# A change to a kernel

A Trainium2 kernel in raw Bass. Each change is traced through the code before it is run; then its result is given, and at the end why.

## The inputs

From the reference program:

~~~python
kernel_name = 'mk_xattn_ffn_d2_seqx_r4_f63f3b'
~~~

The reference program's inputs, by name, type and shape:

~~~text
x: float32 [32, 128, 256]
ctx_1024: float32 [32, 128, 256]
L0_xattn_Wq: float32 [256, 256]
L0_xattn_bq: float32 [256]
L0_xattn_Wk: float32 [256, 256]
L0_xattn_bk: float32 [256]
L0_xattn_Wv: float32 [256, 256]
L0_xattn_bv: float32 [256]
L0_xattn_Wo: float32 [256, 256]
L0_xattn_bo: float32 [256]
L0_ffn_w_freq_real: float32 [256, 256]
L0_ffn_w_freq_imag: float32 [256, 256]
L0_ffn_bias: float32 [256]
L1_xattn_w_qk: float32 [256, 512]
L1_xattn_b_qk: float32 [512]
L1_xattn_w_value: float32 [256, 256]
L1_xattn_b_value: float32 [256]
L1_xattn_w_off: float32 [256, 128]
L1_xattn_b_off: float32 [128]
L1_xattn_w_attw: float32 [256, 64]
L1_xattn_b_attw: float32 [64]
L1_xattn_w_out: float32 [256, 256]
L1_xattn_b_out: float32 [256]
L1_ffn_w_gate: float32 [768, 256]
L1_ffn_w_up: float32 [768, 256]
L1_ffn_w_down: float32 [256, 768]
~~~

## The kernel

This version passes the check below. Parts that the changes do not touch are left out, as marked.

~~~python
from contextlib import ExitStack
import numpy as np
import concourse.bass as bass
from concourse import mybir
F32 = mybir.dt.float32
BF16 = mybir.dt.bfloat16
I16 = mybir.dt.int16
U32 = mybir.dt.uint32
ALU = mybir.AluOpType
ACT = mybir.ActivationFunctionType
AX = mybir.AxisListType
B, L, D = 32, 128, 256
H, DH = 16, 16
DC = D // 128
NP = 4
TOPK = 4
I = 768
IC = I // 128
WBLK = 32
QUAD = 4
NQ = B // QUAD
# ... lines 22 to 29 left out
MAGIC = 1.5 * 2.0 ** 23
QMAX = 32767.0
WMAX = 7.0
def constants():
# ... lines 34 to 65 left out
    mask = np.zeros((QUAD, H, D + QUAD), np.float32)
    for h in range(H):
        mask[:, h, h * DH:(h + 1) * DH] = 1
    for b in range(QUAD):
        mask[b, :, D + b] = 1
    mask = mask.reshape(QUAD * H, D + QUAD)
# ... lines 72 to 83 left out
def staggered(engine, n, steps):
    lag = max(k for k, _ in steps)
    head = lag + 2 + (lag % 2)
    turns = max(0, (n - head) // 2)
    def tick(t, parity, peeled):
        for k, step in steps:
            if not peeled or 0 <= t - k < n:
                step(t - k, (parity - k) % 2)
    for t in range(head):
        tick(t, t % 2, True)
    if turns:
        with engine.Fori(0, turns) as i:
            for u in range(2):
                tick(i * 2 + (head + u), u, False)
    for t in range(head + 2 * turns, n + lag):
        tick(t, t % 2, True)
def late(b, k):
    return not isinstance(b, int) or b >= k
def at(b, n=1):
    return bass.ds(b, n) if not isinstance(b, int) else slice(b, b + n)
def build(nc, x, ctx_in, wq, wk, wv, wo, bq, bk, bv, bo, wfr, wfi, bf, wval, bval, woff, boff,
# ... lines 105 to 108 left out
    with ExitStack() as ctx:
        def sem(name):
            return ctx.enter_context(nc.semaphore(name))
        def sb(name, shape, dt=F32, scope=ctx):
            return scope.enter_context(nc.sbuf_tensor(name, shape, dt))
        bank = [ctx.enter_context(nc.psum_tensor(f"bank{i}", [128, 512], F32)) for i in range(8)]
# ... lines 115 to 120 left out
        sampling = ExitStack()
        down_a = sb("down_a", [128, 2, QUAD * L], F32, sampling)
        sampling.close()
        edge_place = ExitStack()
        w63 = sb("w63", [128, B * H], F32, edge_place)
        edge_place.close()
        xn = sb("xn", [128, 2, D])
        tr_sb = sb("tr_sb", [128, 2, DC, 128])
        peak = sb("peak", [128, 5, 64])
        unit = sb("unit", [128, 8, 8])
# ... lines 131 to 150 stand in the diff
        idn16 = sb("idn16", [128, 128], BF16)
        mask = sb("mask", [QUAD * H, D + QUAD])
        col = sb("col", [128, 129])
        refy, iota = col[:, 0:1], col[:, 1:129]
        bias3 = sb("bias3", [3, NBIAS], BF16)
        after0 = ExitStack()
        sel_place = ExitStack()
        sel_f = sb("sel_f", [ROWS, PT // 2, 2, 128], F32, sel_place)
        sel_place.close()
        parts_place = ExitStack()
        parts = sb("parts", [128, GRP * HB, 3, 2 * PT], BF16, parts_place)
        parts_place.close()
        vz = sb("vz", [128, 2, QUAD, D], F32, after0)
        attT = sb("attT", [128, DC, QUAD * L], F32, after0)
        after0.close()
# ... lines 166 to 170 left out
        lay0 = ExitStack()
        c_sb = sb("c_sb", [128, B, D], F32, lay0)
        split = ExitStack()
# ... lines 174 to 176 left out
        split.close()
        vhat = sb("vhat", [128, B, D], F32, lay0)
        cst = sb("cst", [128, 2, D], F32, lay0)
        fold_place = ExitStack()
        pqT = sb("pqT", [128, 2, DC, D], F32, fold_place)
        fold_place.close()
# ... lines 183 to 187 left out
        setup = ExitStack()
# ... lines 189 to 192 left out
        setup.close()
# ... lines 194 to 205 left out
        lay0.close()
        lay1 = ExitStack()
        ctx_place = ExitStack()
        rows = sb("rows", [ROWS, HB, NQ, QUAD * L], BF16, ctx_place)
        ctx_place.close()
        sb("ctx_keep", [128, B, D], F32, lay1)
        v_sb = sb("v_sb", [128, B, D], F32, lay1)
        v63 = sb("v63", [QUAD * H, NQ, D], F32, lay1)
        w63T = sb("w63T", [QUAD * H, NQ, L], F32, lay1)
        sel = sb("sel", [ROWS, PT // 2, 2, 128], BF16, lay1)
        weigh = ExitStack()
        turn = ExitStack()
        cdup = sb("cdup", [128, 2, DC, 128], F32, turn)
        cst1 = sb("cst1", [128, 2, D], F32, turn)
        turn.close()
# ... lines 221 to 225 left out
        weigh.close()
        sample = ExitStack()
        v63m = sb("v63m", [QUAD * H, D], F32, sample)
        w63m = sb("w63m", [QUAD * H, QUAD, L], F32, sample)
        hat = sb("hat", [128, 4, QUAD * L], F32, sample)
        down_b = sb("down_b", [128, 2, QUAD * L], F32, sample)
        down = [down_a[:, 0, :], down_a[:, 1, :], down_b[:, 0, :], down_b[:, 1, :]]
        sample.close()
        lay1.close()
# ... lines 235 to 245 left out
        proj_done, q_copied, v_copied = sem("proj_done"), sem("q_copied"), sem("v_copied")
        prod_done, sab_done = sem("prod_done"), sem("sab_done")
        corr_done, corr_copied, dve_b = sem("corr_done"), sem("corr_copied"), sem("dve_b")
        d4_ready, exp4_done, wrow_done = sem("d4_ready"), sem("exp4_done"), sem("wrow_done")
        wtr_done, wcol_done, what_mm, what_done = sem("wtr_done"), sem("wcol_done"), sem("what_mm"), sem("what_done")
        pa_done, pb_done, inv_done, oT_copied = sem("pa_done"), sem("pb_done"), sem("inv_done"), sem("oT_copied")
        wo_done, x1_done = sem("wo_done"), sem("x1_done")
        xn2_ready, tr2_done, tr2_copied, mm2_done, x2_done = (
# ... lines 254 to 270 stand in the diff
        wstep, logit_ready, exp_done = sem("wstep"), sem("logit_ready"), sem("exp_done")
        ccx_ready, w63_ready = sem("ccx_ready"), sem("w63_ready")
        load_sel, sel_ready = sem("load_sel"), sem("sel_ready")
        parts_turned, w63_turned, hi_done, res_done, mid_done, lo_done, w63_kept = (
            sem("parts_turned"), sem("w63_turned"), sem("hi_done"), sem("res_done"), sem("mid_done"), sem("lo_done"), sem("w63_kept"))
        rows_kept = [sem("rows_kept_act"), sem("rows_kept_dve")]
        edge_ready, edge_used = sem("edge_ready"), sem("edge_used")
# ... lines 278 to 281 left out
        def at_seq(b):
            return bass.ds(b * L, L) if not isinstance(b, int) else slice(b * L, (b + 1) * L)
        def at_tokens(t):
            return bass.ds(t * QUAD * L, QUAD * L) if not isinstance(t, int) else slice(t * QUAD * L, (t + 1) * QUAD * L)
        def at_piece(t):
            return bass.ds(t * 256, 256) if not isinstance(t, int) else slice(t * 256, (t + 1) * 256)
        def xnorm_sb(b):
            first = (IC * B * L - B * D) + b * D
            return wide[:].rearrange("p c t -> p (c t)")[:, slice(first, first + D) if isinstance(b, int) else bass.ds(first, D)]
        ccx_blocks = ccx[:].rearrange("p b (n k t) -> p (b n) k t", n=HB, k=2)
        ccx_rows = ccx[:].rearrange("p b (n r) -> p (b n) r", n=HB)
        def keep_rows(engine, g, u):
            engine.wait_ge(parts_turned, g * 2 + u + 1)
            for n in range(HB):
                out_rows = rows[:, n, at(g * 2 + u), :].rearrange("p o t -> p (o t)")
                if u == 0:
                    nc.scalar.activation(out_rows, bank[n][0:ROWS, :], ACT.Copy).then_inc(rows_kept[0], 1)
# ... lines 299 to 301 left out
        XL = B // 8
        @block.sync
        def _(sp):
            for i in range(8):
                sp.dma_start(x_sb[:, i * XL:(i + 1) * XL, :], xr[:, i * XL:(i + 1) * XL, :]).then_inc(load_x[i], 16)
            for i in range(8):
                sp.dma_start(c_sb[:, i * XL:(i + 1) * XL, :], cr[:, i * XL:(i + 1) * XL, :]).then_inc(load_ctx[i], 16)
# ... lines 309 to 319 stand in the diff
            sp.wait_ge(stored, 16 * 8)
        @block.gpsimd
        def _(pool):
            nc.gpsimd.memset(half[:], -0.5).then_inc(half_set, 1)
            pool.wait_ge(load_b, 16 * len(BIASES))
            split3 = [bpart[:, k, :] for k in range(3)]
            nc.gpsimd.tensor_copy(split3[0], brow[:]).then_inc(bias_split, 1)
            pool.wait_ge(bias_split, 1)
            nc.gpsimd.tensor_tensor(bres[:], brow[:], split3[0], ALU.subtract).then_inc(bias_split, 1)
# ... lines 329 to 331 left out
            nc.gpsimd.tensor_tensor(split3[2], bres[:], split3[1], ALU.subtract).then_inc(bias_split, 1)
# ... lines 333 to 343 left out
            def stage_ctx(b, s):
                if isinstance(b, int):
                    pool.wait_ge(load_ctx[b // XL], 16)
                if late(b, 2):
                    pool.wait_ge(ft_done, b - 1)
                nc.gpsimd.tensor_copy(cst[:, s, :], c_sb[:, at(b), :]).then_inc(ctx_staged, 1)
            for i in range(8):
                pool.wait_ge(load_ctx[i], 16)
            staggered(pool, B, [(0, stage_ctx)])
            def product_b(b, s):
                if late(b, 2):
                    pool.wait_ge(inv_done, b - 1)
                nc.gpsimd.tensor_tensor(
                    ab[:, s, 1, :].rearrange("p (h d) -> p h d", h=H),
                    vhat[:, at(b), :].rearrange("p o (h d) -> p (o h) d", h=H),
                    what[:, 1, at(b * H, H)].unsqueeze(2).broadcast_to([128, H, DH]),
                    ALU.mult).then_inc(pb_done, 1)
            pool.wait_ge(what_done, 2)
            staggered(pool, B, [(0, product_b)])
            rstd_pow(2)
            rstd_pow(3)
            def stage_ctx1(b, s):
                if late(b, 2):
                    pool.wait_ge(tr3_done, b - 1)
                nc.gpsimd.tensor_copy(cst1[:, s, :], c_sb[:, at(b), :]).then_inc(ctx1_staged, 1)
            staggered(pool, B, [(0, stage_ctx1)])
            pool.wait_ge(load_sel, 16)
            nc.gpsimd.tensor_copy(sel[:], sel_f[:]).then_inc(sel_ready, 1)
            with pool.Fori(0, B // GRP) as g:
                pool.wait_ge(mid_done, g + 1)
                nc.gpsimd.tensor_tensor(parts[:, :, 2, :], ccx_rows, parts[:, :, 1, :], ALU.subtract).then_inc(lo_done, 1)
# ... lines 375 to 380 left out
            def part_heads(q, c):
                if late(q, 1):
                    pool.wait_ge(taken, (q - 1) * 2 * UNITS + (c + 1) * UNITS)
                for r in range(2):
                    def heads(a):
                        return a[:, :, c * 128:(c + 1) * 128].rearrange("p b (m r d) -> p b m r d", r=2, d=DH)[:, :, :, r, :]
                    nc.gpsimd.tensor_copy(heads(vz[:, r]), heads(v_sb[:, at(q * QUAD, QUAD), :])).then_inc(vz_ready, 1)
            def edge(q):
# ... lines 389 to 391 left out
                nc.gpsimd.tensor_tensor(v63m[:], v63[:, at(q), :].rearrange("p o d -> p (o d)"), mask[:, 0:D], ALU.mult).then_inc(edge_ready, 1)
                nc.gpsimd.tensor_tensor(w63m[:], w63T[:, at(q), :].broadcast_to([QUAD * H, QUAD, L]),
                                        mask[:, D:].unsqueeze(2).broadcast_to([QUAD * H, QUAD, L]), ALU.mult).then_inc(edge_ready, 1)
                part_heads(q, 1)
            edge(0)
            with pool.Fori(1, NQ) as q:
                edge(q)
            rstd_pow(4)
# ... lines 400 to 418 stand in the diff
            act.dma_start(small_f[:], c_small).then_inc(load_c, 16)
            act.dma_start(col[:], c_col).then_inc(load_c, 16)
            act.dma_start(mask[:], c_mask).then_inc(load_c, 16)
            for i, w in enumerate((wq, wk, wv, wo)):
                act.dma_start(wnat[:, i], w.rearrange("(c p) d -> p c d", p=128)).then_inc(load_w, 16)
            for name, src in (("bq", bq), ("bk", bk), ("bv", bv), ("bo", bo), ("bf", bf), ("bval", bval), ("bout", bout)):
                act.dma_start(brow[:, BAT[name]:BAT[name] + D], src.rearrange("(a n) -> a n", a=1)).then_inc(load_b, 16)
# ... lines 426 to 439 left out
            for i in range(4):
                act.wait_ge(wt_done, i + 1)
                nc.scalar.activation(wT[:, i], bank[i][:].rearrange("p (c o) -> p c o", c=DC), ACT.Copy).then_inc(wt_copied, 1)
            for i in range(2):
                act.wait_ge(fold_mm, i + 1)
                nc.scalar.activation(pqT[:, i], bank[4 + i][:].rearrange("p (c o) -> p c o", c=DC), ACT.Copy).then_inc(fold_copied, 1)
            act.wait_ge(fold_mm, 3)
            nc.scalar.activation(fold[:], bank[6][:].rearrange("p (c o) -> p c o", c=DC), ACT.Copy).then_inc(fold_copied, 1)
            def copy_ft(b, s):
# ... lines 449 to 451 left out
                nc.scalar.activation(ft_sb[:, s].rearrange("p c t -> p (c t)"), bank[s][:], ACT.Copy).then_inc(ft_copied, 1)
            def copy_qv(b, s):
# ... lines 454 to 456 left out
                nc.scalar.activation(q_sb[:, s, :], bank[2 + s][:, 0:D], ACT.Copy).then_inc(q_copied, 1)
                nc.scalar.activation(vhat[:, at(b), :].rearrange("p o d -> p (o d)"), bank[4 + s][:, 0:D], ACT.Copy).then_inc(v_copied, 1)
            staggered(act, B, [(0, copy_ft), (1, copy_qv)])
            for i in range(9):
                act.wait_ge(gw_turned, i + 1)
                nc.scalar.activation((wgT, wuT, wdT)[i // 3][:].rearrange("p c o -> p (c o)")[:, (i % 3) * 512:(i % 3 + 1) * 512],
                                     bank[6 + i % 2][:], ACT.Copy).then_inc(gw_kept, 1)
# ... lines 464 to 466 left out
            nc.scalar.activation(wcol[:], bank[1][:], ACT.Copy).then_inc(wcol_done, 1)
            for i in range(2):
                act.wait_ge(what_mm, i + 1)
                nc.scalar.activation(what[:, i, :], bank[2 + i][:], ACT.Copy).then_inc(what_done, 1)
            def copy_oT(b, s):
# ... lines 472 to 474 left out
                nc.scalar.activation(oT[:, s].rearrange("p c t -> p (c t)"), bank[4 + s][:, 0:D], ACT.Copy).then_inc(oT_copied, 1)
            staggered(act, B, [(0, copy_oT)])
            def copy_tr2(b, s):
# ... lines 478 to 480 left out
                nc.scalar.activation(tr_sb[:, s].rearrange("p c t -> p (c t)"), bank[s][:, 0:D], ACT.Copy).then_inc(tr2_copied, 1)
            staggered(act, B, [(0, copy_tr2)])
            def copy_tr3(b, s):
# ... lines 484 to 486 left out
                nc.scalar.activation(tr_sb[:, s].rearrange("p c t -> p (c t)"), bank[s][:, 0:D], ACT.Copy).then_inc(tr3_copied, 1)
                cT = bank[s][:, D:].rearrange("p (c t) -> p c t", c=DC)
                nc.scalar.activation(cdup[:, s].rearrange("p c (g j) -> p c g j", g=2),
                                     cT[:, :, JH:].unsqueeze(2).broadcast_to([128, DC, 2, JH]), ACT.Copy).then_inc(tr3_copied, 1)
                nc.scalar.activation(ctx63[:, :, at(b * H, H)], cT[:, :, JH - 1:JH].broadcast_to([128, DC, H]), ACT.Copy).then_inc(tr3_copied, 1)
            def keep_v(b, s):
                act.wait_ge(mm3_done, b + 1)
                nc.scalar.activation(v_sb[:, at(b), :].rearrange("p o d -> p (o d)"), bank[2 + s][:, 0:D], ACT.Copy).then_inc(v_kept, 1)
            staggered(act, B, [(0, copy_tr3), (1, keep_v)])
            for q in range(NQ):
                act.wait_ge(v63_mm, q + 1)
                nc.scalar.activation(v63[:, q, :], bank[4 + q % 2][0:QUAD * H, 0:D], ACT.Copy).then_inc(v63_kept, 1)
            act.wait_ge(sel_ready, 1)
            act.wait_ge(v63_mm, NQ)
            def part_act(g):
# ... lines 502 to 506 left out
                nc.scalar.activation(parts[:, :, 0, :], ccx_rows, ACT.Copy).then_inc(hi_done, 1)
                act.wait_ge(res_done, g + 1)
                nc.scalar.activation(parts[:, :, 1, :], ccx_rows, ACT.Copy).then_inc(mid_done, 1)
                keep_rows(act, g, 0)
            part_act(0)
            with act.Fori(1, B // GRP) as g:
                part_act(g)
            act.wait_ge(w63_turned, 1)
            for u in range(2):
                nc.scalar.activation(w63T[:].rearrange("p (g u) t -> p g u t", u=2)[:, :, u, :],
                                     bank[0][u * QUAD * H:(u + 1) * QUAD * H, :].rearrange("p (g t) -> p g t", t=L), ACT.Copy).then_inc(w63_kept, 1)
# ... lines 518 to 530 left out
            def keep_attT(q, c):
# ... lines 532 to 534 left out
                nc.scalar.activation(attT[:, c, :], bank[4 + c][:], ACT.Copy).then_inc(attT_copied, 1)
            sample_act(0)
            with act.Fori(1, NQ) as q:
                sample_act(q)
            keep_attT(NQ - 1, 1)
            def keep_xq(b, s):
                act.wait_ge(xq_turned, b + 1)
                nc.scalar.activation(xqT[:, :, at_seq(b)], bank[s][:, 0:D].rearrange("p (c t) -> p c t", c=DC),
# ... lines 543 to 567 stand in the diff
                nc.scalar.activation(g, g, ACT.Copy, bias=-MAGIC).then_inc(g_whole, 1)
            def sigmoid(t, s):
# ... lines 570 to 585 stand in the diff
                nc.scalar.activation(hid[:, 2 + s], wide[:, :, at_seq(b)], ACT.Identity, scale=unit[:, 4, 3:4], bias=unit[:, 7, 0:1]).then_inc(o_round, 1)
            act.wait_ge(unit_step, 1 + 5 * 5)
            staggered(act, B, [(0, round_o)])
        @block.tensor
        def _(pe):
            mm = nc.tensor.matmul
            pe.wait_ge(load_c, 64)
            pe.wait_ge(load_w, 16 * 8)
            for i in range(4):
                for oc in range(DC):
                    for dc in range(DC):
                        last = nc.tensor.transpose(bank[i][:, dc * D + oc * 128:dc * D + oc * 128 + 128],
                                                   wnat[:, i, oc, dc * 128:(dc + 1) * 128], IDN)
# ... lines 599 to 602 left out
            for i, terms in enumerate((((wr, C_), (wi, S_)), ((wi, C_), (wr, NS_)))):
                for kc in range(DC):
                    for n, (w, m) in enumerate(terms):
# ... lines 606 to 610 left out
            for ncn in range(DC):
                for i, m in enumerate((CD, NSD)):
# ... lines 613 to 645 left out
            staggered(pe, B, [(0, transform), (1, project)])
            pe.wait_ge(deq_step, 7 * 3)
            blocks = ([(w, c, oc, D) for w in range(2) for c in range(DC) for oc in range(IC)]
                      + [(2, ic, oc, I) for ic in range(IC) for oc in range(DC)])
            for i in range(9):
                if i >= 2:
                    pe.wait_ge(gw_kept, i - 1)
                for k in range(4):
                    w, c, oc, width = blocks[i * 4 + k]
                    last = nc.tensor.transpose(bank[6 + i % 2][:, k * 128:(k + 1) * 128],
                                               deq[:, w, oc * width + c * 128:oc * width + (c + 1) * 128], IDN)
# ... lines 657 to 667 left out
            for i, m in enumerate((FWD, SWP)):
# ... lines 669 to 686 left out
            staggered(pe, B, [(0, inverse), (1, project_out)])
# ... lines 688 to 702 left out
            staggered(pe, B, [(0, turn2), (1, frequency_ffn)])
            def turn3(b, s):
# ... lines 705 to 708 left out
                for i, src in enumerate((xn, cst1)):
# ... lines 710 to 725 left out
            staggered(pe, B, [(0, turn3), (1, project3)])
            for q in range(NQ):
                if q >= 2:
                    pe.wait_ge(v63_kept, q - 1)
                o = bank[4 + q % 2][0:QUAD * H, 0:D]
                mm(o, ones3[:, 0:QUAD * H], bias3[:, BAT["bval"]:BAT["bval"] + D], start=True, stop=False)
                for c in range(DC):
                    last = mm(o, ctx63[:, c, q * QUAD * H:(q + 1) * QUAD * H], wval_sb[:, c, :], start=False, stop=(c == DC - 1))
# ... lines 734 to 737 left out
            def turn_parts(g):
                pe.wait_ge(lo_done, g + 1)
                for u in range(2):
                    if late(g, 1):
                        pe.wait_ge(rows_kept[u], g * HB)
                    for n in range(HB):
                        for b in range(QUAD):
                            last = mm(bank[HB * u + n][0:ROWS, b * L:(b + 1) * L],
                                      parts[:, (u * QUAD + b) * HB + n, :, :].rearrange("p a r -> p (a r)"), idn16[:],
                                      start=(b == 0), stop=(b == QUAD - 1))
                    last.then_inc(parts_turned, 1)
            turn_parts(0)
            with pe.Fori(1, B // GRP) as g:
# ... lines 751 to 759 left out
            def sides(q, c, u):
                for i in range(2):
# ... lines 762 to 764 left out
                    row = rows[:, 2 * c + m // 2, at(q), :].rearrange("p o t -> p (o t)")
# ... lines 766 to 771 left out
            def take(q, c, u):
                pe.wait_ge(hat_done, (q * DC + c) * 2 * UNITS + 2 * u + 2)
                for b in range(QUAD):
                    for i in range(2):
                        m, r, _ = of_unit(u, i)
                        w = c * 128 + 32 * m
                        last = mm(bank[4 + c][32 * m:32 * m + 32, b * 128:(b + 1) * 128], vz[:, r, b, w:w + 32],
                                  hat[:, (u % 2) * 2 + i, b * 128:(b + 1) * 128],
                                  start=False, stop=(u >= UNITS - 2 and b == QUAD - 1), skip_group_check=True)
# ... lines 781 to 792 left out
            def sample_pe(q):
                for c in range(DC):
                    for u in range(UNITS):
# ... lines 796 to 809 left out
                        elif c or late(q, 1):
# ... lines 811 to 816 left out
            with pe.Fori(1, NQ) as q:
# ... lines 818 to 821 left out
            project_att(NQ - 1, 1)
            pe.wait_ge(attT_copied, 2 * NQ)
            def turn_xq(b, s):
                pe.wait_ge(xq_ready, b + 1)
                if late(b, 2):
                    pe.wait_ge(xq_kept, b - 1)
                for c in range(DC):
# ... lines 829 to 850 stand in the diff
                    pe.wait_ge(y_done, b - 1)
# ... lines 852 to 858 stand in the diff
            V = nc.vector
            def moments(b):
                V.bn_stats(stats[:, at(b), :].rearrange("p o s -> p (o s)"), x_sb[:, at(b), :].rearrange("p o d -> p (o d)")).then_inc(bn_done, 1)
            def ln_finish(n):
                me, ve, mo, vo = (stats[:, :, k] for k in (1, 2, 4, 5))
                dve.wait_ge(bn_done, B * n)
                k = 6 * (n - 1)
                V.tensor_tensor(lnt[:, 0, :], me, mo, ALU.add).then_inc(ln_step, 1)
                V.tensor_tensor(lnt[:, 1, :], me, mo, ALU.subtract).then_inc(ln_step, 1)
                V.tensor_tensor(lnt[:, 2, :], ve, vo, ALU.add).then_inc(ln_step, 1)
                dve.wait_ge(ln_step, k + 2)
                V.scalar_tensor_tensor(lnt[:, 3, :], lnt[:, 1, :], 0.25, lnt[:, 1, :], ALU.mult, ALU.mult).then_inc(ln_step, 1)
                dve.wait_ge(ln_step, k + 4)
                V.scalar_tensor_tensor(lnt[:, 2, :], lnt[:, 2, :], 1.0 / D, lnt[:, 3, :], ALU.mult, ALU.add).then_inc(ln_step, 1)
                dve.wait_ge(ln_step, k + 5)
                V.tensor_scalar(lnt[:, 4, :], lnt[:, 2, :], LN_EPS, None, ALU.add).then_inc(ln_step, 1)
                dve.wait_ge(pow_done, n)
                V.scalar_tensor_tensor(nmr[:], lnt[:, 0, :], -0.5, rstd[:], ALU.mult, ALU.mult).then_inc(ln_ready, 1)
                dve.wait_ge(ln_ready, n)
            def normalise(b, s, ready):
                V.tensor_scalar(xn[:, s, :], x_sb[:, at(b), :].rearrange("p o d -> p (o d)"), rstd[:, at(b)], nmr[:, at(b)],
                                ALU.mult, ALU.add).then_inc(ready, 1)
            for b in range(B):
                if b % XL == 0:
                    dve.wait_ge(load_x[b // XL], 16)
# ... lines 884 to 893 left out
            for w in range(3):
                V.tensor_reduce(dsc[:, w, 0, :], ws[w], AX.X, ALU.max, apply_absolute_value=True).then_inc(deq_step, 1)
            for w in range(3):
                dve.wait_ge(deq_step, w + 1)
                V.tensor_scalar(dsc[:, w, 1, :], dsc[:, w, 0, :], 1.0 / WMAX, 1e-12, ALU.mult, ALU.max).then_inc(deq_step, 1)
# ... lines 899 to 901 left out
            for w in range(3):
                dve.wait_ge(deq_step, 6 + w + 1)
                V.tensor_tensor(ws[w], ws[w], spread(dsc[:, w, 2, :]), ALU.mult).then_inc(deq_step, 1)
            for w in range(3):
                dve.wait_ge(deq_step, 9 + w + 1)
                V.tensor_scalar(ws[w], ws[w], MAGIC, MAGIC, ALU.add, ALU.subtract).then_inc(deq_step, 1)
# ... lines 908 to 910 left out
            for w in range(3):
                dve.wait_ge(deq_step, 15 + w + 1)
                V.tensor_tensor(ws[w], ws[w], spread(dsc[:, w, 1, :]), ALU.mult).then_inc(deq_step, 1)
# ... lines 914 to 917 left out
            def products(b, s):
# ... lines 919 to 922 left out
                V.tensor_tensor(ab[:, s, 0, :], q, k, ALU.mult)
                V.tensor_tensor(ab[0:64, s, 1, :], q[0:64], k[64:128], ALU.mult)
                V.tensor_tensor(ab[64:128, s, 1, :], q[64:128], k[0:64], ALU.mult).then_inc(prod_done, 1)
            def head_sums(b, s):
                dve.wait_ge(prod_done, b + 1)
                V.tensor_reduce(sab[:, :, at(b * H, H)], ab[:, s].rearrange("p a (h d) -> p a h d", h=H), AX.X, ALU.add).then_inc(sab_done, 1)
            staggered(dve, B, [(0, norm0), (2, products), (3, head_sums)])
# ... lines 930 to 937 left out
            V.tensor_tensor(w4[:], top8[:, :, 0:TOPK], top8[:, :, 0:1].broadcast_to([128, 4, TOPK]), ALU.subtract).then_inc(d4_ready, 1)
# ... lines 939 to 941 left out
            V.tensor_reduce(z4[:, 0, :], w4[:], AX.X, ALU.add).then_inc(dve_b, 1)
# ... lines 943 to 945 left out
            V.tensor_tensor(w4[:], w4[:], z4[:, 1, :].unsqueeze(2).broadcast_to([128, 4, TOPK]), ALU.mult).then_inc(dve_b, 1)
            for k in range(4):
# ... lines 948 to 950 left out
                for i in range(TOPK):
                    last = V.tensor_scalar(hot[:, i, :], iota, idxf[:, k, i:i + 1], w4[:, k, i:i + 1], ALU.is_equal, ALU.mult)
                last.then_inc(dve_b, 1)
                dve.wait_ge(dve_b, 13 + k)
                V.tensor_reduce(wrow[:, k, :], hot[:].rearrange("p i t -> p t i"), AX.X, ALU.add).then_inc(wrow_done, 1)
            def product_a(b, s):
                if late(b, 2):
                    dve.wait_ge(inv_done, b - 1)
                V.tensor_tensor(ab[:, s, 0, :].rearrange("p (h d) -> p h d", h=H),
                                vhat[:, at(b), :].rearrange("p o (h d) -> p (o h) d", h=H),
                                what[:, 0, at(b * H, H)].unsqueeze(2).broadcast_to([128, H, DH]),
                                ALU.mult).then_inc(pa_done, 1)
            def add_x(b, s, done, source, landed):
                dve.wait_ge(done, b + 1)
                xb = x_sb[:, at(b), :].rearrange("p o d -> p (o d)")
                V.tensor_tensor(xb, source[:, 0:D], xb, ALU.add).then_inc(landed, 1)
# ... lines 967 to 973 left out
            staggered(dve, B, [(0, product_a), (2, lambda b, s: add_x(b, s, wo_done, bank[6 + s], x1_done)), (3, moments_of(x1_done))])
# ... lines 975 to 979 left out
            staggered(dve, B, [(0, norm2), (2, lambda b, s: add_x(b, s, mm2_done, bank[2 + s], x2_done)), (3, moments_of(x2_done))])
# ... lines 981 to 985 left out
            def keep_off(b, s):
                dve.wait_ge(mm3_done, b + 1)
                dve.wait_ge(v_kept, b + 1)
                V.tensor_copy(off[:, at(b), :].rearrange("p o n -> p (o n)"), bank[2 + s][:, D:D + 3 * HP]).then_inc(off_kept, 1)
            staggered(dve, B, [(0, norm3), (2, keep_off)])
# ... lines 991 to 993 left out
            def sampling_weights(g):
                o = off[:, at(g * GRP, GRP), :]
# ... lines 996 to 1005 left out
                V.tensor_reduce(ts[:, 0, :].rearrange("p (b h) -> p b h", b=GRP), att4, AX.X, ALU.max).then_inc(wstep, 1)
                V.tensor_scalar(tx[:], offx, 0.0, 1.0, ALU.max, ALU.min).then_inc(wstep, 1)
                V.tensor_scalar(ty[:], offy, refy, 0.0, ALU.add, ALU.max).then_inc(wstep, 1)
                after(1)
                V.tensor_tensor(point(te[:]), att4, heads(ts[:, 0, :]), ALU.subtract).then_inc(logit_ready, 1)
                after(2)
                V.tensor_scalar(tx[:], tx[:], 1.0, L / 2.0, ALU.add, ALU.mult).then_inc(wstep, 1)
                after(3)
                V.tensor_scalar(ty[:], ty[:], 1.0, 1.0, ALU.min, ALU.add).then_inc(wstep, 1)
                after(4)
                V.tensor_scalar(tx[:], tx[:], 0.5, None, ALU.subtract).then_inc(wstep, 1)
                after(5)
                V.tensor_scalar(ty[:], ty[:], 1.0, -0.5, ALU.subtract, ALU.mult).then_inc(wstep, 1)
                after(6)
                V.tensor_scalar(td[:], tx[:], -1.0, JH * 1.0, ALU.mult, ALU.add).then_inc(wstep, 1)
                dve.wait_ge(exp_done, g + 1)
                V.tensor_reduce(ts[:, 1, :].rearrange("p (b h) -> p b h", b=GRP), point(te[:]), AX.X, ALU.add).then_inc(wstep, 1)
# ... lines 1023 to 1025 left out
                V.tensor_tensor(point(te[:]), point(te[:]), heads(ts[:, 2, :]), ALU.mult).then_inc(wstep, 1)
# ... lines 1027 to 1031 left out
                V.scalar_tensor_tensor(ccx_blocks[:, :, 1, :], blocks(ty[:]), 1.0, blocks(te[:]), ALU.add, ALU.mult).then_inc(wstep, 1)
                after(12)
                V.tensor_tensor(ccx_blocks[:, :, 0, :], ccx_blocks[:, :, 1, :], blocks(tx[:]), ALU.mult).then_inc(ccx_ready, 1)
                V.scalar_tensor_tensor(blocks(tc[:]), blocks(td[:]), 0.0, ccx_blocks[:, :, 1, :], ALU.max, ALU.mult).then_inc(wstep, 1)
                after(13)
                V.tensor_reduce(w63[:, at(g * GRP * H, GRP * H)].rearrange("p (b h) -> p b h", b=GRP), point(tc[:]), AX.X, ALU.add).then_inc(w63_ready, 1)
                dve.wait_ge(hi_done, g + 1)
                V.tensor_tensor(ccx_rows, ccx_rows, parts[:, :, 0, :], ALU.subtract).then_inc(res_done, 1)
                keep_rows(dve, g, 1)
            sampling_weights(0)
            with dve.Fori(1, B // GRP) as g:
# ... lines 1043 to 1059 left out
            def add_out(q, i):
                dve.wait_ge(out_mm, 2 * q + i + 1)
                xb = x_sb[:, at(q * QUAD + 2 * i, 2), :]
                V.tensor_tensor(xb, bank[5][:].rearrange("p (b d) -> p b d", b=2), xb, ALU.add).then_inc(x3_done, 1)
            def moments_out(q, i):
                dve.wait_ge(x3_done, 2 * q + i + 1)
                for b in range(2):
                    moments(q * QUAD + 2 * i + b)
            sample_dve(0)
            with dve.Fori(1, NQ) as q:
# ... lines 1070 to 1075 left out
            V.memset(unit[:, 5:8, :], 1.0).then_inc(unit_step, 1)
            dve.wait_ge(unit_step, 1)
            V.memset(unit[:, 7, 0:1], MAGIC)
            def norm4(b, s):
                V.tensor_scalar(xnorm_sb(b), x_sb[:, at(b), :].rearrange("p o d -> p (o d)"), rstd[:, at(b)], nmr[:, at(b)],
                                ALU.mult, ALU.add).then_inc(xn4_done, 1)
            def peak4(b, s):
                dve.wait_ge(xn4_done, b + 1)
                V.tensor_reduce(peak[:, 0, at(b)], xnorm_sb(b), AX.X, ALU.max, apply_absolute_value=True).then_inc(xpeak, 1)
            staggered(dve, B, [(0, norm4), (1, peak4)])
            def make_unit(n, count):
                V.tensor_reduce(unit[:, n, 0:1], peak[:, n, 0:count], AX.X, ALU.max).then_inc(peak_col, 1)
                dve.wait_ge(peak_all, n + 1)
                raw = unit[:, 5, n:n + 1]
                k = n * 5 + 1
                V.tensor_tensor(unit[:, n, 4:5], unit[:, n, 1:2], raw, ALU.mult).then_inc(unit_step, 1)
                dve.wait_ge(unit_step, k + 1)
                V.tensor_scalar(unit[:, n, 2:3], unit[:, n, 4:5], 1.0 / QMAX, 1e-12, ALU.mult, ALU.max).then_inc(unit_step, 1)
                dve.wait_ge(unit_step, k + 2)
                V.reciprocal(unit[:, n, 5:6], unit[:, n, 2:3]).then_inc(unit_step, 1)
                dve.wait_ge(unit_step, k + 3)
# ... lines 1097 to 1106 stand in the diff
            dve.wait_ge(xpeak, B)
            make_unit(0, B)
            def quantise_x(b, s):
                if late(b, 2):
# ... lines 1111 to 1136 stand in the diff
            def gated(t, s):
                dve.wait_ge(sig_whole, t + 1)
                g = wide[:, :, at_piece(t)]
                V.scalar_tensor_tensor(g, sig[:, s], 0.0, g, ALU.max, ALU.mult).then_inc(g2_done, 1)
# ... lines 1141 to 1159 stand in the diff
                    dve.wait_ge(down_out, b - 1)
                V.tensor_scalar(hid[:, s], hid[:, 2 + s], MAGIC, None, ALU.subtract).then_inc(o_whole, 1)
            def add_y(b, s):
# ... lines 1163 to 1169 stand in the diff
        "L1_xattn_b_value", "L1_xattn_w_off", "L1_xattn_b_off", "L1_xattn_w_attw", "L1_xattn_b_attw", "L1_xattn_w_out",
        "L1_xattn_b_out", "L1_ffn_w_gate", "L1_ffn_w_up", "L1_ffn_w_down"]
def kernel(**inputs):
    import concourse.bacc as _bacc
    from concourse.bass_utils import run_bass_kernel_spmd as _run
    nc = _bacc.Bacc("TRN2", target_bir_lowering=False, num_devices=1)
    arrays, args = {}, []
    named = [(n, np.ascontiguousarray(inputs[n])) for n in _INS] + list(constants().items())
    for name, a in named:
        arrays[f"in_{name}_dram"] = a
        args.append(nc.dram_tensor(f"in_{name}_dram", a.shape, mybir.dt.from_np(a.dtype), kind="ExternalInput").ap())
    args.append(nc.dram_tensor("out_0_dram", (B, L, D), F32, kind="ExternalOutput").ap())
    build(nc, *args)
    return _run(nc, [arrays], core_ids=[0]).results[0]["out_0_dram"]
~~~

## The check

Each version is built for the chip and then run in the instruction-level simulator with its race detector on. The run must end, and the outputs must be finite and agree with the reference within bounds. A version can fail by a data race, a semaphore race, a deadlock, NaN or inf, wrong values, a read of memory that it has not written, or a refusal by the build. The simulator fills memory that was never written with NaN and refuses most reads of bytes that still belong to an earlier tile. The race detector takes semaphore waits and drains, with what follows from them, as order. Queue order serves between TensorE's matmuls and transposes, except in the row-tile case below; on another engine it does not order a compute instruction's write after an earlier compute instruction's read, whatever the distance. It also counts as data races, when nothing orders them, two engines on one PSUM bank and 32-partition quadrant, reads included; two matmuls from different row tiles of one tiling mode into one bank and quadrant; and two Pool instructions in which different Q7 cores both read or both write the same 16 partitions, the cores being counted from each operand's start partition. A wait on an engine's compute instruction covers its earlier compute instructions. Most reads of SBUF or PSUM bytes last written under another tensor's name are refused, padding included.

## Change 1, to the kernel above

~~~diff
--- before.py
+++ after.py
@@ -131,20 +131,19 @@
         wgT = sb("wgT", [128, DC, I])
         wuT = sb("wuT", [128, DC, I])
         wdT = sb("wdT", [128, IC, D])
+        x_sb = sb("x_sb", [128, B, D])
         ffn = ExitStack()
-        x_place = ExitStack()
-        x_sb = sb("x_sb", [128, B, D], F32, x_place)
-        x_place.close()
-        up16 = sb("up16", [128, IC, B * L], I16, ffn)
         wide = sb("wide", [128, IC, B * L], F32, ffn)
-        xnorm = ExitStack()
-        xqT = sb("xqT", [128, DC, B * L], I16, xnorm)
-        xqs = sb("xqs", [128, 2, DC, QUAD * L], F32, xnorm)
-        xnorm.close()
-        sig = sb("sig", [128, 2, IC, 256], F32, ffn)
+        xqT = sb("xqT", [128, DC, B * L], I16, ffn)
+        xqs = sb("xqs", [128, 2, DC, QUAD * L], F32, ffn)
+        sig_place = ExitStack()
+        sig = sb("sig", [128, 2, IC, 256], F32, sig_place)
+        sig_place.close()
+        up_place = ExitStack()
+        ups = sb("ups", [128, 2, IC, QUAD * L], F32, up_place)
+        up_place.close()
         hid = sb("hid", [128, 4, IC, 128], F32, ffn)
         ffn.close()
-        x_again = sb("x_again", [128, B, D])
         small_f = sb("small_f", [3, 2, 128])
         small = sb("small", [3, 2, 128], BF16)
         dc3, ones3 = small[:, 0, :], small[:, 1, :]
@@ -254,17 +253,15 @@
             sem("xn2_ready"), sem("tr2_done"), sem("tr2_copied"), sem("mm2_done"), sem("x2_done"))
         stored = sem("stored")
         load_g, deq_step, gw_turned, gw_kept = sem("load_g"), sem("deq_step"), sem("gw_turned"), sem("gw_kept")
-        spilled, reloaded = sem("spilled"), sem("reloaded")
         xn4_done, xpeak, xq_ready, xq_turned, xq_kept = (
             sem("xn4_done"), sem("xpeak"), sem("xq_ready"), sem("xq_turned"), sem("xq_kept"))
         peak_col, peak_all, unit_step = sem("peak_col"), sem("peak_all"), sem("unit_step")
         xqs_ready, hid_mm, hid_kept, hid_peak = sem("xqs_ready"), sem("hid_mm"), sem("hid_kept"), sem("hid_peak")
-        up_round, up_kept = sem("up_round"), sem("up_kept")
+        up_peak, up_round, up_whole = sem("up_peak"), sem("up_round"), sem("up_whole")
         g_round, g_whole, sig_done, sig_round, sig_whole, g2_done, g2_peak = (
             sem("g_round"), sem("g_whole"), sem("sig_done"), sem("sig_round"), sem("sig_whole"), sem("g2_done"), sem("g2_peak"))
         g2_round, o_done, o_peak = sem("g2_round"), sem("o_done"), sem("o_peak")
         o_round, o_whole, down_out, y_done = sem("o_round"), sem("o_whole"), sem("down_out"), sem("y_done")
-        spill = nc.dram_tensor("x_spill", (B, L, D), F32, kind="Internal").ap().rearrange("b l d -> l b d")
         ctx1_staged, xn3_ready, tr3_done, tr3_copied = sem("ctx1_staged"), sem("xn3_ready"), sem("tr3_done"), sem("tr3_copied")
         mm3_done, v_kept, off_kept = sem("mm3_done"), sem("v_kept"), sem("off_kept")
         v63_mm, v63_kept = sem("v63_mm"), sem("v63_kept")
@@ -309,11 +306,6 @@
             sp.wait_ge(wo_done, B)
             sp.dma_start(sel_f[:], c_sel).then_inc(load_sel, 16)
             sp.wait_ge(x3_done, 2 * NQ)
-            sp.dma_start(spill, x_sb[:]).then_inc(spilled, 16)
-            sp.wait_ge(spilled, 16)
-            sp.wait_ge(o_done, 2 * NQ)
-            for i in range(8):
-                sp.dma_start(x_sb[:, i * XL:(i + 1) * XL, :], spill[:, i * XL:(i + 1) * XL, :]).then_inc(reloaded, 16)
             for i in range(8):
                 sp.wait_ge(y_done, (i + 1) * XL)
                 sp.dma_start(outr[:, i * XL:(i + 1) * XL, :], x_sb[:, i * XL:(i + 1) * XL, :]).then_inc(stored, 16)
@@ -400,19 +392,29 @@
             def all_peak(n):
                 pool.wait_ge(peak_col, n + 1)
                 nc.gpsimd.partition_all_reduce(unit[:, n, 1:2], unit[:, n, 0:1], 128, bass.bass_isa.ReduceOp.max).then_inc(peak_all, 1)
-            def widen(t, s):
-                if late(t, 2):
-                    pool.wait_ge(hid_mm, (t - 1) * IC)
-                nc.gpsimd.tensor_copy(xqs[:, s], xqT[:, :, at_tokens(t % NQ if isinstance(t, int) else t)]).then_inc(xqs_ready, 1)
+            def widen(t, s, before=0):
+                if before or late(t, 2):
+                    pool.wait_ge(hid_mm, (before + t - 1) * IC)
+                nc.gpsimd.tensor_copy(xqs[:, s], xqT[:, :, at_tokens(t)]).then_inc(xqs_ready, 1)
             all_peak(0)
             pool.wait_ge(xq_kept, B)
-            for t in range(NQ):
-                widen(t, t % 2)
+            for t in range(2):
+                widen(t, t)
+            with pool.Fori(1, NQ // 2) as i:
+                for u in range(2):
+                    widen(i * 2 + u, u)
             all_peak(1)
-            for t in range(NQ, 2 * NQ):
-                widen(t, t % 2)
-            for n in range(2, 5):
-                all_peak(n)
+            with pool.Fori(0, NQ // 2) as i:
+                for u in range(2):
+                    widen(i * 2 + u, u, NQ)
+            all_peak(2)
+            for t in range(2):
+                widen(t, t, 2 * NQ)
+            all_peak(3)
+            with pool.Fori(1, NQ // 2) as i:
+                for u in range(2):
+                    widen(i * 2 + u, u, 2 * NQ)
+            all_peak(4)
         @block.scalar
         def _(act):
             act.dma_start(big[:], c_big).then_inc(load_c, 16)
@@ -543,25 +545,15 @@
                                      ACT.Copy, bias=-MAGIC).then_inc(xq_kept, 1)
             staggered(act, B, [(0, keep_xq)])
             act.wait_ge(xq_kept, B)
-            def fresh_tokens(t):
-                return bass.ds(act.snap(t * (QUAD * L)), QUAD * L)
-            def keep_hidden(t, n0):
-                if n0:
-                    act.wait_ge(up_kept, t + 1)
+            def keep_gate(t):
                 for oc in range(IC):
-                    n = n0 + t * IC + oc
-                    act.wait_ge(hid_mm, n + 1)
-                    tokens = at_tokens(t) if oc else fresh_tokens(t)
-                    nc.scalar.activation(wide[:, oc, tokens], bank[2 + oc][:], ACT.Copy).then_inc(hid_kept, 1)
-            def keep_up(t):
-                act.wait_ge(up_round, t + 1)
-                nc.scalar.activation(up16[:, :, at_tokens(t)], wide[:, :, at_tokens(t)], ACT.Copy, bias=-MAGIC).then_inc(up_kept, 1)
+                    act.wait_ge(hid_mm, t * IC + oc + 1)
+                    nc.scalar.activation(wide[:, oc, at_tokens(t)], bank[2 + oc][:], ACT.Copy).then_inc(hid_kept, 1)
             with act.Fori(0, NQ) as t:
-                keep_hidden(t, 0)
-            act.wait_ge(spilled, 16)
-            with act.Fori(0, NQ) as t:
-                keep_up(t)
-                keep_hidden(t, NQ * IC)
+                keep_gate(t)
+            def round_gate(t, s):
+                g = wide[:, :, at_piece(t)]
+                nc.scalar.activation(g, g, ACT.Identity, scale=unit[:, 1, 3:4], bias=unit[:, 7, 0:1]).then_inc(g_round, 1)
             def whole_gate(t, s):
                 act.wait_ge(g_round, t + 1)
                 g = wide[:, :, at_piece(t)]
@@ -570,16 +562,26 @@
                 act.wait_ge(g_whole, t + 1)
                 if late(t, 2):
                     act.wait_ge(g2_done, t - 1)
-                nc.scalar.activation(sig[:, s], wide[:, :, at_piece(t)], ACT.Sigmoid, scale=unit[:, 2, 2:3]).then_inc(sig_done, 1)
+                nc.scalar.activation(sig[:, s], wide[:, :, at_piece(t)], ACT.Sigmoid, scale=unit[:, 1, 2:3]).then_inc(sig_done, 1)
             def round_sigmoid(t, s):
                 act.wait_ge(sig_done, t + 1)
                 nc.scalar.activation(sig[:, s], sig[:, s], ACT.Copy, scale=65536.0, bias=MAGIC).then_inc(sig_round, 1)
-            staggered(act, 2 * NQ, [(0, whole_gate), (3, round_sigmoid), (2, sigmoid)])
+            act.wait_ge(unit_step, 1 + 2 * 5)
+            staggered(act, 2 * NQ, [(0, round_gate), (2, whole_gate), (5, round_sigmoid), (4, sigmoid)])
+            def round_up(t, s):
+                if late(t, 2):
+                    act.wait_ge(o_done, t - 1)
+                for oc in range(IC):
+                    act.wait_ge(hid_mm, (2 * NQ + t) * IC + oc + 1)
+                    nc.scalar.activation(ups[:, s, oc, :], bank[2 + oc][:], ACT.Identity,
+                                         scale=unit[:, 2, 3:4], bias=unit[:, 7, 0:1]).then_inc(up_round, 1)
             def round_g2(t, s):
-                g = wide[:, :, at_piece(t)]
+                if isinstance(t, int) and t == 0:
+                    act.wait_ge(unit_step, 1 + 4 * 5)
+                g = wide[:, :, at_tokens(t)]
                 nc.scalar.activation(g, g, ACT.Identity, scale=unit[:, 3, 3:4], bias=unit[:, 7, 0:1]).then_inc(g2_round, 1)
-            act.wait_ge(unit_step, 1 + 4 * 5)
-            staggered(act, 2 * NQ, [(0, round_g2)])
+            act.wait_ge(unit_step, 1 + 3 * 5)
+            staggered(act, NQ, [(0, round_up), (0, round_g2)])
             def round_o(b, s):
                 if late(b, 2):
                     act.wait_ge(o_whole, b - 1)
@@ -829,22 +831,22 @@
                     last = nc.tensor.transpose(bank[s][:, c * 128:(c + 1) * 128], xn[:, s, c * 128:(c + 1) * 128], IDN)
                 last.then_inc(xq_turned, 1)
             staggered(pe, B, [(0, turn_xq)])
-            def hidden(t, s, w):
-                pe.wait_ge(xqs_ready, t + 1)
+            def hidden(t, s, w, before, freed):
+                pe.wait_ge(xqs_ready, before + t + 1)
                 for oc in range(IC):
                     if late(t, 1):
-                        pe.wait_ge(hid_kept, (t - 1) * IC + oc + 1)
+                        pe.wait_ge(freed, (t - 1) * IC + oc + 1)
                     for c in range(DC):
                         last = mm(bank[2 + oc][:], w[:, c, oc * 128:(oc + 1) * 128], xqs[:, s, c, :], start=(c == 0), stop=(c == DC - 1))
                     last.then_inc(hid_mm, 1)
-            for t in range(2):
-                hidden(t, t, wuT)
-            with pe.Fori(1, NQ // 2) as i:
-                for u in range(2):
-                    hidden(i * 2 + u, u, wuT)
-            with pe.Fori(NQ // 2, NQ) as i:
-                for u in range(2):
-                    hidden(i * 2 + u, u, wgT)
+            for k, (w, freed, last_freed) in enumerate(((wgT, hid_kept, None), (wuT, up_peak, hid_kept), (wuT, up_round, up_peak))):
+                if last_freed is not None:
+                    pe.wait_ge(last_freed, NQ * IC)
+                for t in range(2):
+                    hidden(t, t, w, k * NQ, freed)
+                with pe.Fori(1, NQ // 2) as i:
+                    for u in range(2):
+                        hidden(i * 2 + u, u, w, k * NQ, freed)
             def down_product(b, s):
                 pe.wait_ge(o_whole, b + 1)
                 if late(b, 2):
@@ -852,7 +854,7 @@
                 for ic in range(IC):
                     last = mm(bank[s][:, 0:D], hid[:, s, ic, :], wdT[:, ic, :], start=(ic == 0), stop=(ic == IC - 1))
                 last.then_inc(down_out, 1)
-            pe.wait_ge(hid_kept, 2 * NQ * IC)
+            pe.wait_ge(up_round, NQ * IC)
             staggered(pe, B, [(0, down_product)])
         @block.vector
         def _(dve):
@@ -1097,10 +1099,10 @@
                 V.tensor_tensor(unit[:, n, 3:4], unit[:, n, 5:6], raw, ALU.mult).then_inc(unit_step, 1)
                 if n == 0:
                     V.tensor_copy(unit[:, 5, 1:3], unit[:, 0, 2:3].broadcast_to([128, 2])).then_inc(unit_step, 1)
-                elif n == 2:
-                    V.tensor_scalar(unit[:, 5, 3:4], unit[:, 2, 2:3], 1.0 / 65536, None, ALU.mult).then_inc(unit_step, 1)
+                elif n == 1:
+                    V.tensor_scalar(unit[:, 5, 3:4], unit[:, 1, 2:3], 1.0 / 65536, None, ALU.mult).then_inc(unit_step, 1)
                 elif n == 3:
-                    V.tensor_tensor(unit[:, 5, 4:5], unit[:, 3, 2:3], unit[:, 1, 2:3], ALU.mult).then_inc(unit_step, 1)
+                    V.tensor_tensor(unit[:, 5, 4:5], unit[:, 3, 2:3], unit[:, 2, 2:3], ALU.mult).then_inc(unit_step, 1)
                 else:
                     V.tensor_copy(unit[:, 6, n:n + 1], unit[:, n, 2:3]).then_inc(unit_step, 1)
                 dve.wait_ge(unit_step, k + 5)
@@ -1111,26 +1113,18 @@
                     dve.wait_ge(xq_turned, b - 1)
                 V.tensor_scalar(xn[:, s, :], xnorm_sb(b), unit[:, 0, 3:4], MAGIC, ALU.mult, ALU.add).then_inc(xq_ready, 1)
             staggered(dve, B, [(0, quantise_x)])
-            def peak_hidden(t, n):
-                dve.wait_ge(hid_kept, ((n - 1) * NQ + t + 1) * IC)
-                V.tensor_reduce(peak[:, n, at(t)], wide[:, :, at_tokens(t)], AX.XY, ALU.max, apply_absolute_value=True).then_inc(hid_peak, 1)
+            def peak_gate(t):
+                dve.wait_ge(hid_kept, (t + 1) * IC)
+                V.tensor_reduce(peak[:, 1, at(t)], wide[:, :, at_tokens(t)], AX.XY, ALU.max, apply_absolute_value=True).then_inc(hid_peak, 1)
             with dve.Fori(0, NQ) as t:
-                peak_hidden(t, 1)
+                peak_gate(t)
             dve.wait_ge(hid_peak, NQ)
             make_unit(1, NQ)
-            def round_up(t):
-                g = wide[:, :, at_tokens(t)]
-                V.tensor_scalar(g, g, unit[:, 1, 3:4], MAGIC, ALU.mult, ALU.add).then_inc(up_round, 1)
-            round_up(0)
-            with dve.Fori(1, NQ) as t:
-                round_up(t)
-                peak_hidden(t - 1, 2)
-            peak_hidden(NQ - 1, 2)
-            dve.wait_ge(hid_peak, 2 * NQ)
-            make_unit(2, NQ)
-            def round_gate(t, s):
-                g = wide[:, :, at_piece(t)]
-                V.tensor_scalar(g, g, unit[:, 2, 3:4], MAGIC, ALU.mult, ALU.add).then_inc(g_round, 1)
+            def peak_up(t, s):
+                for j in range(IC // 2):
+                    dve.wait_ge(hid_mm, NQ * IC + t * (IC // 2) + j + 1)
+                    V.tensor_reduce(peak[:, 2, at(t * (IC // 2) + j)], bank[2 + s * (IC // 2) + j][:], AX.X, ALU.max,
+                                    apply_absolute_value=True).then_inc(up_peak, 1)
             def whole_sigmoid(t, s):
                 dve.wait_ge(sig_round, t + 1)
                 V.tensor_scalar(sig[:, s], sig[:, s], MAGIC, 65535.0, ALU.subtract, ALU.min).then_inc(sig_whole, 1)
@@ -1141,19 +1135,25 @@
             def peak_gated(t, s):
                 dve.wait_ge(g2_done, t + 1)
                 V.tensor_reduce(peak[:, 3, at(t)], wide[:, :, at_piece(t)], AX.XY, ALU.max, apply_absolute_value=True).then_inc(g2_peak, 1)
-            staggered(dve, 2 * NQ, [(0, round_gate), (5, gated), (4, whole_sigmoid), (6, peak_gated)])
+            staggered(dve, 2 * NQ, [(0, peak_up), (1, gated), (0, whole_sigmoid), (2, peak_gated)])
+            dve.wait_ge(up_peak, NQ * IC)
+            make_unit(2, NQ * IC)
             dve.wait_ge(g2_peak, 2 * NQ)
             make_unit(3, 2 * NQ)
+            def whole_up(t, s):
+                dve.wait_ge(up_round, (t + 1) * IC)
+                V.tensor_scalar(ups[:, s], ups[:, s], MAGIC, None, ALU.subtract).then_inc(up_whole, 1)
             def hidden_product(t, s):
+                dve.wait_ge(up_whole, t + 1)
                 dve.wait_ge(g2_round, t + 1)
-                g = wide[:, :, at_piece(t)]
-                V.scalar_tensor_tensor(g, g, MAGIC, up16[:, :, at_piece(t)], ALU.subtract, ALU.mult).then_inc(o_done, 1)
+                g = wide[:, :, at_tokens(t)]
+                V.scalar_tensor_tensor(g, g, MAGIC, ups[:, s], ALU.subtract, ALU.mult).then_inc(o_done, 1)
             def peak_product(t, s):
                 dve.wait_ge(o_done, t + 1)
-                V.tensor_reduce(peak[:, 4, at(t)], wide[:, :, at_piece(t)], AX.XY, ALU.max, apply_absolute_value=True).then_inc(o_peak, 1)
-            staggered(dve, 2 * NQ, [(0, hidden_product), (1, peak_product)])
-            dve.wait_ge(o_peak, 2 * NQ)
-            make_unit(4, 2 * NQ)
+                V.tensor_reduce(peak[:, 4, at(t)], wide[:, :, at_tokens(t)], AX.XY, ALU.max, apply_absolute_value=True).then_inc(o_peak, 1)
+            staggered(dve, NQ, [(0, whole_up), (0, hidden_product), (1, peak_product)])
+            dve.wait_ge(o_peak, NQ)
+            make_unit(4, NQ)
             def whole_hidden(b, s):
                 dve.wait_ge(o_round, b + 1)
                 if late(b, 2):
@@ -1163,7 +1163,6 @@
                 dve.wait_ge(down_out, b + 1)
                 xb = x_sb[:, at(b), :].rearrange("p o d -> p (o d)")
                 V.scalar_tensor_tensor(xb, bank[s][:, 0:D], unit[:, 4, 2:3], xb, ALU.mult, ALU.add).then_inc(y_done, 1)
-            dve.wait_ge(reloaded, 16 * 8)
             staggered(dve, B, [(0, whole_hidden), (2, add_y)])
 _INS = ["x", "ctx_1024", "L0_xattn_Wq", "L0_xattn_Wk", "L0_xattn_Wv", "L0_xattn_Wo", "L0_xattn_bq", "L0_xattn_bk",
         "L0_xattn_bv", "L0_xattn_bo", "L0_ffn_w_freq_real", "L0_ffn_w_freq_imag", "L0_ffn_bias", "L1_xattn_w_value",
~~~

### Trace

1. Hunks in the diff's order.
 - Layout: `x_sb` becomes permanent, `up16` and `x_again` go, `ups` [128, 2, IC, 512] F32 arrives, and `sig`, `ups`, `hid` share a start.
 - Semaphores: `spilled`, `reloaded`, `up_kept` go; `up_peak`, `up_whole` come.
 - Sync: the spill and reload go.
 - Pool: `widen` runs three passes of 8, with `all_peak` between.
 - Scalar: `keep_gate`, `round_gate`, `round_up`; `round_g2` works on 512 tokens.
 - Tensor: three `hidden` passes, wgT, wuT, wuT, in banks 2 to 7.
 - Vector: `make_unit` branches swap 1 and 2; `peak_up` reads PSUM; `whole_up` is new; products go by 512 tokens; the `reloaded` wait goes.

2. Layout, with X the start of `x_sb`. It takes 32·256·4 = 32 KiB, `wide` 96 KiB at X+32, `xqT` 16 KiB at X+128, `xqs` 8 KiB at X+144. `sig` (12 KiB), `ups` (24 KiB) and `hid` (12 KiB) all start at X+152, so the end is X+176. The old end was X+168. After `ffn.close()`, `small_f` starts at X+32, as it did behind `x_again`. The tensors in lines 115 to 120 are left out, so X and the total cannot be formed.

3. Does the earlier start of `wide` destroy live data? `xnorm_sb` starts at element 16384, so norm4 writes X+96 to X+128. The sampling tensors there end with the last project and `x3_done`, which the moments wait for before `rstd` exists. Scalar, Pool and Tensor uses reach that point through `attT_copied`, `edge_ready`, `vz_ready` and `out_mm`. The low part of `wide` is first written by `keep_gate`, behind `hid_mm`, which follows `xq_kept` and all of norm4 and `quantise_x`. Later code reads only `x_sb`, `unit`, `peak` and the weights, which lie below X+32. No overlap survives.

4. Pool pass 0: t=0 and 1 fill slots 0 and 1 without a wait; t=2 waits `hid_mm` 6, t=7 waits 36 (t=5 complete). Pass 1: t=0 waits (8+0-1)·6 = 42, the end of gate tile 6 in slot 0; t=1 waits 48. Pass 2: t=0 waits 90, t=1 waits 96, t=2 waits 102, t=7 waits 132. Each wait names the tile two earlier in that slot.

5. Tensor: `pe.wait_ge(xqs_ready, before + t + 1)` asks for 1..8, 9..16, 17..24. Pass 0 frees by `hid_kept`; before pass 1 comes `hid_kept` 48; within it tile 1, oc 0 asks `up_peak` 1. Before pass 2 comes `up_peak` 48; within it `up_round` (t-1)·6+oc+1. Each bank's reader thus releases it, and no engine pair meets in one bank.

6. `peak_up(t, s)` waits 48 + 3t + j + 1 and reads bank 2 + 3s + j. t=0: counts 49 to 51, banks 2 to 4. t=1: 52 to 54, banks 5 to 7. t=15: 94 to 96, banks 5 to 7. Tile t//2 with oc = 3s + j gives the same counts. Peak columns run 0 to 47, inside 64. VectorE may read fp32 PSUM, and there is one tensor input.

7. Could the gate pipeline lock? In one Scalar tick: `round_gate(t)`, `whole_gate(t-2)`, `round_sigmoid(t-5)`, `sigmoid(t-4)`. `sigmoid(t)` from t=2 needs `g2_done` t-1, that is gated(t-2). On Vector, gated(t-2) runs in tick t-1, needing only `sig_whole` t-1, supplied by tick t-2. That needs `round_sigmoid(t-2)`, issued one Scalar tick before `round_sigmoid(t-1)` and ahead of `sigmoid(t)`. Vector also waits for Tensor pass 1, which needs Pool's `all_peak(1)`; `make_unit(1)` has already passed it. The chain moves.

8. Data order in that loop: `round_gate` overwrites `wide`, which `peak_gate` read; `act.wait_ge(unit_step, 1 + 2 * 5)` follows `hid_peak` 8 through `make_unit(1)`. `whole_gate` waits `g_round`, `sigmoid` waits `g_whole`, `gated` waits `sig_whole`, which follows both Scalar uses. `sig` slot reuse is closed by `g2_done`.

9. `unit_step`: 1 after the memset, then 6, 11, 16, 21, 26 after units 0 to 4. Gate needs 11, `round_up` needs unit 2 and waits 16, `round_g2(0)` needs unit 3 and waits 21. In values: raw for 1 and 2 is x's scale; `unit[:, 5, 3:4]` is the gate scale over 65536; `unit[:, 5, 4:5]` is unit 3 times unit 2, the up scale. Sigmoid uses unit 1. The swap is consistent in every printed use.

10. Does a peak reduction cycle exist around pass 2? `make_unit(2)` needs `all_peak(2)`, placed after pass 1's widening. `make_unit(3)` needs `all_peak(3)`, behind widen 0 and 1, which ask 90 and 96, all of pass 1. Pass 2 tile 0 then needs only `up_peak` 48; tile 1 needs `up_round`, given by `round_up(0)`. Scalar then stops at 21, which Vector and Pool reach without pass 2's later tiles. Pool goes on to t=2 at 102. No cycle remains.

11. `ups` over `sig`: `round_up(0)` waits 16, and Vector's unit 2 instructions come after every `gated`; a wait on an engine's compute instruction covers its earlier compute instructions. Slot reuse: `round_up(2)` waits `o_done` 1, `round_up(7)` waits 6, matching product t-2. `whole_up(t)` waits 6(t+1); the product waits `up_whole` t+1 and `g2_round` t+1. In the first trip Scalar issues `round_up(0)`, `round_g2(0)`; in the last, with lag 0, head is 2 and three turns reach t=7.

12. `hid` over `ups`: `round_o` waits for 26, after `o_peak` 8 and every product. It writes `hid[:, 2 + s]` before `whole_hidden` reads that name, and `whole_hidden` writes `hid[:, s]` before the product reads it. So no bytes are read under a former name.

13. Removed waits: `spilled`, `reloaded` and `o_done` on Sync guarded only `x_sb`'s reuse by `up16`. `x_sb` now has no alias, and stores still wait `y_done` (i+1)·4. Nothing else depended on them.

14. Rounding by Scalar `Identity` with scale and bias is one fused rounding, as the Trainium skill states for ScalarE, so MAGIC rounding yields integers; ties differ minutely. Pointer scale and bias and PSUM input are legal there.

15. No fault is found. The riskiest new access is `ups` over `sig`, closed by `act.wait_ge(unit_step, 1 + 3 * 5)` behind all `gated`. The residual risk is space, 8 KiB more at the end of the stage with X unseen. The forecast is that the version should pass.

Verdict before the run: it passes the check (chance of passing: 83 in 100).

### Result

The version passed the check.

## Why change 1 passed

A near version deadlocked:

~~~text
DeadlockException: Deadlock detected!
simulate(): machine quiescent with 45 timeline(s) still parked — deadlock:
  core 0 I-1363: parked on SemWait { wait: SyncWait { sync_type: semaphore, id: 175, ant_name: Some("unit_step"), wait_mode: sem_ge_imm, wait_value: Some(21), wait_reg: None }, receive_overhead_ns: 4 }
  core 0 I-3129: parked on SemWait { wait: SyncWait { sync_type: semaphore, id: 181, ant_name: Some("up_round"), wait_mode: sem_ge_imm, wait_value: Some(1), wait_reg: None }, receive_overhead_ns: 29 }
[cut]
~~~

From that version to this one:

~~~diff
--- before.py
+++ after.py
@@ -405,9 +405,14 @@
                     widen(i * 2 + u, u)
             all_peak(1)
-            for k in range(1, 3):
-                with pool.Fori(0, NQ // 2) as i:
-                    for u in range(2):
-                        widen(i * 2 + u, u, k * NQ)
-                all_peak(1 + k)
+            with pool.Fori(0, NQ // 2) as i:
+                for u in range(2):
+                    widen(i * 2 + u, u, NQ)
+            all_peak(2)
+            for t in range(2):
+                widen(t, t, 2 * NQ)
+            all_peak(3)
+            with pool.Fori(1, NQ // 2) as i:
+                for u in range(2):
+                    widen(i * 2 + u, u, 2 * NQ)
             all_peak(4)
         @block.scalar
@@ -572,7 +577,9 @@
                                          scale=unit[:, 2, 3:4], bias=unit[:, 7, 0:1]).then_inc(up_round, 1)
             def round_g2(t, s):
+                if isinstance(t, int) and t == 0:
+                    act.wait_ge(unit_step, 1 + 4 * 5)
                 g = wide[:, :, at_tokens(t)]
                 nc.scalar.activation(g, g, ACT.Identity, scale=unit[:, 3, 3:4], bias=unit[:, 7, 0:1]).then_inc(g2_round, 1)
-            act.wait_ge(unit_step, 1 + 4 * 5)
+            act.wait_ge(unit_step, 1 + 3 * 5)
             staggered(act, NQ, [(0, round_up), (0, round_g2)])
             def round_o(b, s):
~~~

The weakest place is the second up pass, where four engines can come to wait in a ring. Tensor's tile 1 waits for `up_round` 1, which needs Scalar's `round_up(0)`. Scalar must later have `unit_step` 21, which needs Vector's `make_unit(3)` and so Pool's `all_peak(3)`.

What keeps it right: Pool widens only tiles 0 and 1 (`hid_mm` 90 and 96, all from earlier passes) before `all_peak(3)`. Scalar starts `round_up` at 16 and asks for 21 only before `round_g2(0)`.

In the near version `all_peak(3)` stood behind all eight `widen` calls. Tile 2 asks 102, which tile 0 meets; tile 3 asks 108, which needs tile 1. Scalar asked for 21 before any `round_up`. The message shows waits on `unit_step` 21 (I-1363) and `up_round` 1 (I-3129), likely Scalar and Tensor; Pool's wait at `hid_mm` 108 is not printed.

By the code (not run), the Pool order alone breaks the ring. The moved 21 alone would not: `round_g2(0)` would stop Scalar after `round_up(0)`, and Pool would stall at 114.

The rule, a wait whose increment sits behind it in a cycle never ends, comes from the code and the message.

On a chip. No chip run of this version is shown, and a pass in the simulator leaves that open.

The trace in hindsight. The forecast was right. Step 10 decided it: "behind widen 0 and 1, which ask 90 and 96, all of pass 1", and Scalar stopping at 21 only after `round_up(0)`. Its counts recompute.

Step 13 is false in "`spilled`, `reloaded` and `o_done` on Sync": Sync waited on `spilled` and `o_done` and only incremented `reloaded`. The removed `reloaded` wait, 16·8, stood on Vector, and a second `spilled` wait on Scalar. Its conclusion stands.

Step 3 rests partly on left-out lines for the end of the sampling stage, step 2 on the unseen base X. The pass settles the space doubt of step 15 and, for the simulator, the overlaps.

To carry over. When a multi-pass pipeline feeds a reduction whose result gates the consumer that frees its banks, check that the in-order producer issues the reduction before any step that waits for a bank that consumer must free.
